# A change to a kernel

A Trainium2 kernel in raw Bass. Each change is traced through the code before it is run; then its result is given, and at the end why.

## The inputs

The reference program's inputs, by name, type and shape:

~~~text
L0_attn_hidden_states: float32 [8, 512, 128]
L0_attn_Wq: float32 [128, 128]
L0_attn_bq: float32 [128]
L0_attn_Wk: float32 [128, 128]
L0_attn_bk: float32 [128]
L0_attn_Wv: float32 [128, 128]
L0_attn_bv: float32 [128]
L0_attn_Wo: float32 [128, 128]
L0_attn_bo: float32 [128]
L0_attn_lambda_q1: float32 [16]
L0_attn_lambda_k1: float32 [16]
L0_attn_lambda_q2: float32 [16]
L0_attn_lambda_k2: float32 [16]
L0_attn_ln_w: float32 [128]
L0_attn_ln_b: float32 [128]
L0_ffn_W1: float32 [8, 128, 512]
L0_ffn_b1: float32 [8, 512]
L0_ffn_W2: float32 [8, 512, 128]
L0_ffn_b2: float32 [8, 128]
~~~

## The kernel

This version passes the check below. Parts that the changes do not touch are left out, as marked.

~~~python
import concourse.bass as bass
from concourse import mybir
from contextlib import ExitStack
F32 = mybir.dt.float32
BF16 = mybir.dt.bfloat16
I32 = mybir.dt.int32
ALU = mybir.AluOpType
ACT = mybir.ActivationFunctionType
AX = mybir.AxisListType
P = 128
B, S, D = 8, 512, 128
HEADS, HD = 8, 16
HALF = HEADS // 2
C = S // P
NT = B * C
EXP = 8
FF = 4 * D
FC = FF // P
FT = NT + (EXP * (P - 1)) // P
LAM_INIT = 0.8
OUT_SCALE = 1.0 - LAM_INIT
EPS = 1e-5
SCALE = 1.0 / HD ** 0.5
PARTS = 3
Q_PART = [0, 1, 2, 0, 1, 0]
K_PART = [0, 0, 0, 1, 1, 2]
MAX_ROW = len(Q_PART) * HD
KROWS = MAX_ROW + PARTS
VW = 32
STK = 3
PR = 8
T_B2, T_W1, T_B1 = 0, D, D + FF
TW = D + FF + FC
LAG = 24
LN_GROUPS = ((0, 1), (1, 3), (3, 6), (6, 8))
POOL_NORM = (6, 7)
STATS_AT = (-60, -59, -58, -57, -56, -54, -52, -50)
SHIFT_AT = (-58.5, -55.5, -51, -49)
NORM_AT = (-58, -55.4, -55.3, -50.9, -50.8, -48.5, -48.6, -48.3)
FOLD_QK_AT = -61
QKV_AT = (-57.9, 4, 40, 72, 104, 136, 168, 200)
FIRST_PROJECT = (-51.5, -51.4)
FIRST_SPLIT = (-49.8, -48.9)
FIRST_STACK = (-48.88, -48.87, -48.86, -48.85)
ROUTE_AT = (-47, -46, -40.5)
TOKENS_AT = -45
ROWS_AT = (-44, -43.9, -43.8, -43.7)
INVERT_AT = -40
W2_AT = -48.35
B1_AT = -49.45
TABLE_AT = -46
FFN_FIRST = 6.0
FFN_PACE = 5.3
H1, D0, D1 = 1.01, 3.3, 3.85
TT = 1.5
EXP_OFF, PV_OFF = 0.2, 3.5
GATHER_PACE = 3.9
Z_SLACK = 4
FOLD_AT = 9
GATE_STEPS = 4
POOL_FINISH = (5, 6)
DVE_FINISH = tuple(b for b in range(B) if b not in POOL_FINISH)
FINISH_AT = (8.1, 8.2, 12.1, 12.2, 14.5, 8.1, 8.2, 18)
ROW_GROUPS = 4
RING = 3
WB = 3
XS = 3
def schedule():
    steps = []
    def at(time, *step):
        steps.append((time, len(steps), step))
    for b in range(B):
# ... lines 73 to 75 left out
        qkv = QKV_AT[b]
        at(qkv, "transpose_x", b)
        for i in range(2):
            at(qkv + 3 + 4 * i if b else FIRST_PROJECT[i], "project", b, i)
            at(qkv + 5 + 4 * i if b else FIRST_SPLIT[i], "split", b, i)
        at(32 * b + LAG - 27.8 if b else FOLD_AT + 7.2, "values", b)
        for j in range(4):
            at(qkv + (9.5, 11, 14, 15.5)[j] if b else FIRST_STACK[j], "stack", b, j)
# ... lines 84 to 102 left out
    at(W2_AT + 0.01, "ones")
# ... lines 104 to 106 left out
    at(TABLE_AT, "table")
# ... lines 108 to 116 left out
        at(t - TT, "turn_tile", f)
# ... lines 118 to 126 left out
    last = 32 * B + LAG
# ... lines 128 to 131 left out
def gated_attention_moe(nc, x, wq, bq, wk, bk, wv, bv, wo, bo, lq1, lk1, lq2, lk2,
                        ln_w, ln_b, w1, b1, w2, b2, out):
    steps = schedule()
    uses, fills = {}, {}
    for s in steps:
        if s == ("route", 1) or s[0] in ("invert", "transpose_x", "project", "values", "turn_max", "turn_o", "turn_z",
                                         "project_o", "bias_o", "b1", "turn_tile", "down_first", "hidden"):
# ... lines 139 to 145 left out
    xn_rows = nc.dram_tensor("xn_rows", (NT * P, D), F32, kind="Internal").ap()
    sorted_y = nc.dram_tensor("sorted_y", (FT * P, D), F32, kind="Internal").ap()
    ctx = ExitStack()
    with ctx:
        def sb(name, shape, dt=F32):
            return ctx.enter_context(nc.sbuf_tensor(name, shape, dt))
        def bank(name):
            return ctx.enter_context(nc.psum_tensor(name, [P, 512], F32))
        def sem(name):
            return ctx.enter_context(nc.semaphore(name))
        ident = sb("ident", [P, P])
        before = sb("before", [P, P])
        ones = sb("ones", [P, P])
        iota_bf = sb("iota_bf", [P, P], BF16)
        row_of = sb("row_of", [P, 1])
        iota = sb("iota", [P, 40])
# ... lines 162 to 164 left out
        wv_sb = sb("wv_sb", [P, D])
        wo_sb = sb("wo_sb", [P, D])
        wqk = sb("wqk", [P, 2, D])
        qk_bias = sb("qk_bias", [P, 2])
        bv_sb = sb("bv_sb", [P, D])
        bo_sb = sb("bo_sb", [P, D])
        lams = sb("lams", [P, 4, HD])
# ... lines 172 to 175 left out
        lnw_sb = sb("lnw_sb", [P, 1])
        lnb_sb = sb("lnb_sb", [P, 1])
# ... lines 178 to 182 left out
        table = sb("table", [P, (EXP + 1) * TW])
        w2_sb = sb("w2_sb", [P, (EXP + 1) * FF])
# ... lines 185 to 191 left out
        xT = sb("xT", [P, 2, S])
        parts = sb("parts", [P, 2, PARTS, S], BF16)
        rest = sb("rest", [P, 2, S])
        qs = sb("qs", [P, STK, HEADS, S], BF16)
        ks = sb("ks", [P, STK, HEADS, S], BF16)
# ... lines 197 to 202 left out
        ones_bf = sb("ones_bf", [PARTS, S], BF16)
        b1_rows = sb("b1_rows", [EXP * FC, P])
        probs = sb("probs", [P, PR, S])
        oT = sb("oT", [P, 2, S])
# ... lines 207 to 217 left out
        v01 = sb("v01", [P, NT])
        v_abs = sb("v_abs", [P, NT])
        n_abs = sb("n_abs", [P, NT])
        sign = sb("sign", [P, NT])
        h = sb("h", [P, NT])
        wrap = sb("wrap", [P, 3, NT])
        count = sb("count", [P, EXP])
        tiles_of = sb("tiles_of", [P, EXP])
        tile_end = sb("tile_end", [P, EXP])
        tile_base = sb("tile_base", [P, EXP])
# ... lines 228 to 231 left out
        texp = sb("texp", [P, FT], I32)
# ... lines 233 to 236 left out
        pair = sb("pair", [P, WB, 2 * TW])
        x_again = table[:, 0:NT * D].rearrange("p (t d) -> p t d", d=D)
        hT = sb("hT", [P, 2, 2 * FC, P])
        work = hT[:, :, :, :].rearrange("p a k n -> p (a k n)")
        cmp = work[:, 0:512]
        onehot = work[:, 512:768].rearrange("p (e t) -> p e t", e=EXP)
# ... lines 243 to 263 left out
        small_loaded = sem("small_loaded")
        expert_loaded = sem("expert_loaded")
        w2_loaded = sem("w2_loaded")
        shift_ready = sem("shift_ready")
        b1_loaded = sem("b1_loaded")
        lam_dots = sem("lam_dots")
# ... lines 270 to 275 left out
        table_ready = sem("table_ready")
# ... lines 277 to 281 left out
        shared_filled = sem("shared_filled")
        counts_read = sem("counts_read")
        xT_ready = sem("xT_ready")
        high_ready = sem("high_ready")
        rest_ready = sem("rest_ready")
        mid_ready = sem("mid_ready")
        low_ready = sem("low_ready")
        stacked = [sem(f"stacked{i}") for i in range(STK)]
# ... lines 290 to 318 left out
        pair_loaded = [sem(f"pair_loaded{i}") for i in range(WB)]
# ... lines 320 to 332 left out
        def row(ap):
            return ap.rearrange("(a n) -> a n", a=1)
        SMALL = 6
        def finish(eng, ops, b, link):
            eng.wait_ge(gate_ready, b * GATE_STEPS // B + 1)
            eng.wait_ge(x_reloaded[b], 16)
            eng.wait_ge(s_ready, b + 1)
            tok = slice(C * b, C * b + C)
            link(ops.tensor_tensor(s_sb[:, tok, :], s_sb[:, tok, :], yg[:, tok, :], ALU.mult))
            return ops.tensor_tensor(s_sb[:, tok, :], s_sb[:, tok, :], x_again[:, tok, :], ALU.add)
        @block.sync
        def _(sp):
            def load_x(b):
                sp.dma_start(xin[:, C * b:C * b + C, :], x_v[b]).then_inc(x_loaded[b], 16)
# ... lines 347 to 349 left out
            w2_tab = w2_sb[:, :].rearrange("p (e c n) -> p e c n", c=FC, n=D)
            for half in range(2):
                pick = slice(EXP // 2 * half, EXP // 2 * (half + 1))
                sp.dma_start(tab[:, pick, T_W1:T_W1 + FF],
                             w1[pick].rearrange("e d n -> d e n")).then_inc(expert_loaded, 16)
            sp.dma_start(tab[:, EXP, T_W1:T_W1 + FF], w1[0]).then_inc(expert_loaded, 16)
            sp.dma_start(tab[:, 0:EXP, T_B2:T_B2 + D],
                         b2.unsqueeze(0).to_broadcast([P, EXP, D])).then_inc(expert_loaded, 16)
            sp.dma_start(tab[:, EXP, T_B2:T_B2 + D], b2[0:1].to_broadcast([P, D])).then_inc(expert_loaded, 16)
            sp.dma_start(wv_sb[:, :], wv).then_inc(small_loaded, 16)
            sp.dma_start(bv_sb[:, :], row(bv).to_broadcast([P, D])).then_inc(small_loaded, 16)
            sp.dma_start(wo_sb[:, :], wo).then_inc(small_loaded, 16)
            sp.dma_start(bo_sb[:, :], row(bo).to_broadcast([P, D])).then_inc(small_loaded, 16)
            sp.dma_start(lnw_sb[:, :], ln_w.rearrange("(p a) -> p a", a=1)).then_inc(small_loaded, 16)
            sp.dma_start(lnb_sb[:, :], ln_b.rearrange("(p a) -> p a", a=1)).then_inc(small_loaded, 16)
            def stack(queue, b, j):
                i, half = divmod(j, 2)
                dst, order = ((qs, Q_PART), (ks, K_PART))[i]
                for blk in range(3 * half, 3 * half + 3):
                    queue.dma_start(dst[blk * HD:(blk + 1) * HD, b % STK, :, :],
                                    parts[:, i, order[blk], :]).then_inc(stacked[b % STK], 16)
            for s in steps:
                kind = s[0]
                if kind == "stack":
                    b, j = s[1:]
                    sp.wait_ge(low_ready, 2 * b + j // 2 + 1)
                    if b >= STK:
                        sp.wait_ge(exp_done, 32 * (b - STK + 1))
                    stack(sp, b, j)
                elif kind == "store_xn":
# ... lines 380 to 383 left out
                elif kind == "ones":
                    sp.wait_ge(dve_consts, 1)
                    for slot_b in range(STK):
                        sp.dma_start(ks[MAX_ROW:KROWS, slot_b, :, :],
                                     ones_bf[:, :].unsqueeze(1).to_broadcast([PARTS, HEADS, S])).then_inc(ones_stacked, 16)
                elif kind == "load_w2":
                    for e in range(EXP):
                        sp.dma_start(w2_tab[:, e, :, :],
                                     w2[e].rearrange("(c p) n -> p c n", p=P)).then_inc(w2_loaded, 16)
                    sp.dma_start(w2_tab[:, EXP, :, :],
                                 w2[0].rearrange("(c p) n -> p c n", p=P)).then_inc(w2_loaded, 16)
# ... lines 395 to 400 left out
                elif kind == "load_tile":
                    f = s[1]
                    if f == 0:
                        sp.wait_ge(texp_ready, 1)
                        sp.wait_ge(inverse_ready, 1)
                        sp.wait_ge(table_ready, 1)
                        sp.wait_ge(b1_ready, 1)
                    if f >= WB:
                        sp.wait_ge(y_ready, f - WB + 1)
                    e = sp.value_load(texp[0:1, f:f + 1], min_val=0, max_val=EXP - 1)
                    sp.dma_start(pair[:, f % WB, :], table[:, bass.ds(e * TW, 2 * TW)]).then_inc(pair_loaded[f % WB], 16)
# ... lines 412 to 429 left out
        def _(pool):
            chain = [0]
            def link(ins):
                chain[0] += 1
                ins.then_inc(pool_chain, 1)
                pool.wait_ge(pool_chain, chain[0])
# ... lines 436 to 443 left out
            g.memset(neg_half[:, :], -0.5).then_inc(consts_ready, 1)
# ... lines 445 to 449 left out
            for s in steps:
# ... lines 451 to 465 left out
                elif kind == "table":
                    pool.wait_ge(expert_loaded, 16 * 5)
                    tab = table[:, :].rearrange("p (e w) -> p e w", e=EXP + 1)
                    g.tensor_tensor(tab[:, 0:EXP, T_B2:T_B2 + D], tab[:, 0:EXP, T_B2:T_B2 + D],
                                    tab[:, 1:EXP + 1, T_B2:T_B2 + D], ALU.add).then_inc(table_ready, 1)
                elif kind == "load_tile":
# ... lines 472 to 477 left out
                    pool.indirect_dma_start(
                        xs[:, f % XS, :], None, xn_rows,
                        bass.IndirectOffsetOnAxis(ap=inverse[:, f:f + 1], axis=0)).then_inc(tile_loaded[f % XS], 16)
                elif kind == "split" and s[1] == 0:
                    i = s[2]
                    pool.wait_ge(mid_ready, i + 1)
                    g.tensor_tensor(parts[:, i, 2, :], rest[:, i, :], parts[:, i, 1, :],
                                    ALU.subtract).then_inc(low_ready, 1)
                elif kind == "split" and s[1] >= 2:
                    b, i = s[1:]
                    n = 2 * b + i
                    pool.wait_ge(rest_ready, n + 1)
                    if b >= 1:
                        pool.wait_ge(stacked[(b - 1) % STK], 12 * 16 * ((b - 1) // STK + 1))
                    g.tensor_copy(parts[:, i, 1, :], rest[:, i, :]).then_inc(mid_ready, 1)
                    pool.wait_ge(mid_ready, n + 1)
                    g.tensor_tensor(parts[:, i, 2, :], rest[:, i, :], parts[:, i, 1, :],
                                    ALU.subtract).then_inc(low_ready, 1)
# ... lines 496 to 516 left out
        def _(act):
# ... lines 518 to 520 left out
            for i, vec in enumerate((bq, bk)):
                act.dma_start(qk_bias[:, i:i + 1], vec.rearrange("(h d) -> d h", d=HD),
                              allow_slow_non_contiguous=True).then_inc(qk_loaded, 16)
            act.dma_start(lams[:, 0, :], row(lq1).to_broadcast([P, HD])).then_inc(lam_dots, 16)
            act.dma_start(lams[:, 1, :], row(lq2).to_broadcast([P, HD])).then_inc(lam_dots, 16)
            act.dma_start(lams[:, 2, :], row(lk1).to_broadcast([P, HD])).then_inc(lam_dots, 16)
            act.dma_start(lams[:, 3, :], row(lk2).to_broadcast([P, HD])).then_inc(lam_dots, 16)
            act.dma_start(b1_rows[:, :], b1.rearrange("e (c p) -> (e c) p", p=P)).then_inc(b1_loaded, 16)
            for s in steps:
# ... lines 530 to 537 left out
                elif kind == "transpose_x" and s[1] == 0:
                    act.wait_ge(shared_filled, fills[s])
                    a.activation(xT[:, 0, :], shared[:, :], ACT.Copy).then_inc(xT_ready, 1)
                elif kind == "norm" and s[1] not in POOL_NORM:
                    b = s[1]
                    act.wait_ge(shift_ready, 1 + [b >= end for _, end in LN_GROUPS].index(False))
                    for t in range(C * b, C * b + C):
                        last = a.activation(xn[:, t, :], xin[:, t, :], ACT.Identity,
# ... lines 546 to 550 left out
                elif kind == "project":
# ... lines 552 to 555 left out
                    if b >= 1:
                        act.wait_ge(stacked[(b - 1) % STK], 12 * 16 * ((b - 1) // STK + 1))
                    a.activation(parts[:, i, 0, :], shared[:, :], ACT.Identity,
                                 bias=qk_bias[:, i:i + 1]).then_inc(high_ready, 1)
                elif kind == "split" and s[1] < 2:
                    b, i = s[1:]
                    act.wait_ge(rest_ready, 2 * b + i + 1)
                    a.activation(parts[:, i, 1, :], rest[:, i, :], ACT.Copy).then_inc(mid_ready, 1)
                elif kind == "exp":
                    n = s[1]
                    act.wait_ge(exp_filled, n + 1)
                    if n >= PR:
                        act.wait_ge(pv_done, (n - PR) // 4 + 1)
# ... lines 569 to 597 left out
        def _(dve):
            v = nc.vector
            chain = [0]
            def link(ins):
                chain[0] += 1
                ins.then_inc(dve_chain, 1)
                dve.wait_ge(dve_chain, chain[0])
# ... lines 605 to 624 left out
            def count_groups():
# ... lines 626 to 631 left out
                c3 = cmp[:, 0:NT * 15].rearrange("p (t k) -> p t k", k=15)
                link(v.tensor_tensor(c3, v_abs[:, :].unsqueeze(2).to_broadcast([P, NT, 15]),
                                     iota[:, 1:16].unsqueeze(1).to_broadcast([P, NT, 15]), ALU.is_ge))
                link(v.tensor_reduce(n_abs[:, :], c3, AX.X, ALU.add))
                link(v.tensor_scalar(sign[:, :], v01[:, :], 0.0, 2.0, ALU.is_ge, ALU.mult))
                link(v.scalar_tensor_tensor(h[:, :], sign[:, :], -1.0, n_abs[:, :], ALU.add, ALU.mult))
                v.tensor_scalar(wrap[:, 0, :], h[:, :], 0.0, 8.0, ALU.is_lt, ALU.mult)
                v.tensor_scalar(wrap[:, 1, :], h[:, :], -8.0, 8.0, ALU.is_lt, ALU.mult)
                link(v.tensor_scalar(wrap[:, 2, :], h[:, :], 8.0, -8.0, ALU.is_ge, ALU.mult))
                for i in range(3):
                    link(v.tensor_tensor(h[:, :], h[:, :], wrap[:, i, :], ALU.add))
                link(v.tensor_tensor(onehot[:, :, :], h[:, :].unsqueeze(1).to_broadcast([P, EXP, NT]),
                                     iota[:, 0:EXP].unsqueeze(2).to_broadcast([P, EXP, NT]), ALU.is_equal))
                v.tensor_reduce(count[:, :], onehot[:, :, :], AX.X, ALU.add).then_inc(count_ready, 1)
                flat = work[:, 768:1024]
                link(v.tensor_tensor_scan(flat, work[:, 512:768], zeros,
                                          0.0, ALU.add, ALU.add))
                v.tensor_tensor(seen[:, :, :], seen[:, :, :], onehot[:, :, :], ALU.subtract).then_inc(seen_ready, 1)
            def make_slots(fill, shared):
                dve.wait_ge(shared_filled, fill)
                c2 = cmp[:, 0:EXP * NT].rearrange("p (e k) -> p e k", k=NT)
                link(v.tensor_scalar(tile_base[:, :], shared[:, EXP:2 * EXP], 1.0 / P, None, ALU.mult))
                link(v.tensor_tensor(c2, tile_base[:, :].unsqueeze(2).to_broadcast([P, EXP, NT]),
                                     iota[:, 0:NT].unsqueeze(1).to_broadcast([P, EXP, NT]), ALU.is_gt))
                link(v.tensor_reduce(tiles_of[:, :], c2, AX.X, ALU.add))
                link(v.tensor_tensor_scan(tile_end[:, :], tiles_of[:, :], zeros[:, 0:EXP], 0.0, ALU.add, ALU.add))
                link(v.tensor_tensor(tile_base[:, :], tile_end[:, :], tiles_of[:, :], ALU.subtract))
                v.scalar_tensor_tensor(base[:, :], tile_base[:, :], float(P), shared[:, 0:EXP],
                                       ALU.mult, ALU.add).then_inc(counts_read, 1)
                dve.wait_ge(counts_read, 1)
                dve.wait_ge(seen_ready, 1)
                link(v.tensor_tensor(base[:, :], base[:, :], seen[:, :, 0], ALU.subtract))
                link(v.tensor_tensor(seen[:, :, :], seen[:, :, :],
                                     base[:, :].unsqueeze(2).to_broadcast([P, EXP, NT]), ALU.add))
                link(v.tensor_tensor(seen[:, :, :], seen[:, :, :], onehot[:, :, :], ALU.mult))
                link(v.tensor_reduce(slot_f[:, :], seen[:, :, :].rearrange("p e t -> p t e"), AX.X, ALU.add))
                v.tensor_copy(slot[:, :], slot_f[:, :]).then_inc(slots_ready, 1)
                dve.wait_ge(slots_ready, 1)
                v.tensor_scalar(slot_row_i, slot[:, :], P - 1, None, ALU.bitwise_and)
                link(v.tensor_scalar(slot_tile_i, slot[:, :], 7, None, ALU.logical_shift_right))
                v.tensor_copy(slot_row, slot_row_i)
                v.tensor_copy(slot_tile, slot_tile_i).then_inc(slots_split, 1)
            def find_tokens():
                dve.wait_ge(slots_split, 1)
                link(v.tensor_tensor(in_tile, slot_tile.unsqueeze(2).to_broadcast([P, NT, FT]),
                                     iota_bf[:, 0:FT].unsqueeze(1).to_broadcast([P, NT, FT]), ALU.is_equal))
                v.tensor_tensor(token[:, :, 0, :], in_tile,
                                iota_bf[:, 0:NT].unsqueeze(2).to_broadcast([P, NT, FT]), ALU.mult)
                v.tensor_scalar(token[:, :, 1, :], in_tile, row_of[:, 0:1], None, ALU.mult).then_inc(token_ready, 1)
            def find_rows(q):
                for t in range(NT // ROW_GROUPS * q, NT // ROW_GROUPS * (q + 1)):
                    last = v.tensor_scalar(at_row[:, t, :], iota_bf[:, :], slot_row[:, t:t + 1], None, ALU.is_equal)
                last.then_inc(at_row_ready, 1)
            def tile_experts():
                c1 = cmp[:, 0:FT * (EXP - 1)].rearrange("p (f e) -> p f e", e=EXP - 1)
                link(v.tensor_tensor(c1, iota[:, 0:FT].unsqueeze(2).to_broadcast([P, FT, EXP - 1]),
                                     tile_base[:, 1:EXP].unsqueeze(1).to_broadcast([P, FT, EXP - 1]), ALU.is_ge))
                link(v.tensor_reduce(texp_f[:, :], c1, AX.X, ALU.add))
                v.tensor_copy(texp[:, :], texp_f[:, :]).then_inc(texp_ready, 1)
            for s in steps:
# ... lines 692 to 704 left out
                elif kind == "shift":
# ... lines 706 to 710 left out
                    v.scalar_tensor_tensor(shift[:, tok], mv[:, tok, 0], -1.0, rstd[:, tok],
                                           ALU.mult, ALU.mult).then_inc(shift_ready, 1)
                elif kind == "transpose_x" and s[1] >= 1:
                    b = s[1]
                    dve.wait_ge(shared_filled, fills[s])
                    if b >= 2:
                        dve.wait_ge(shared_filled, fills[("values", b - 2)])
                    v.tensor_copy(xT[:, b % 2, :], shared[:, :]).then_inc(xT_ready, 1)
                elif kind == "project":
                    b, i = s[1:]
                    dve.wait_ge(high_ready, 2 * b + i + 1)
                    if b >= 1:
                        dve.wait_ge(low_ready, 2 * b + i - 1)
                    v.scalar_tensor_tensor(rest[:, i, :], shared[:, :], qk_bias[:, i:i + 1], parts[:, i, 0, :],
                                           ALU.add, ALU.subtract).then_inc(rest_ready, 1)
                elif kind == "split" and s[1] == 1:
                    b, i = s[1:]
                    dve.wait_ge(mid_ready, 2 * b + i + 1)
                    v.tensor_tensor(parts[:, i, 2, :], rest[:, i, :], parts[:, i, 1, :],
                                    ALU.subtract).then_inc(low_ready, 1)
# ... lines 731 to 835 left out
                elif kind == "turn_tile":
# ... lines 837 to 861 left out
        def _(pe):
            t = nc.tensor
            def free(use):
                if use >= RING:
                    pe.wait_ge(*reader[use - RING])
            reader = {}
            for s, use in uses.items():
                kind = s[0]
                reader[use] = {
                    "transpose_x": lambda: (xT_ready, s[1] + 1),
                    "project": lambda: (rest_ready, 2 * s[1] + s[2] + 1),
# ... lines 873 to 881 left out
                    "turn_tile": lambda: (xsT_ready, s[1] + 1),
# ... lines 883 to 886 left out
            pe.wait_ge(consts_ready, 1)
            for s in steps:
# ... lines 889 to 901 left out
                elif kind == "project":
# ... lines 903 to 907 left out
                    free(uses[s])
                    t.matmul(shared[:, :], wqk[:, i, :], xT[:, b % 2, :], start=True, stop=True).then_inc(shared_filled, 1)
                elif kind == "values":
                    b = s[1]
# ... lines 912 to 1002 left out
                elif kind == "turn_tile":
# ... lines 1004 to 1018 left out
                elif kind in ("down_first", "down"):
# ... lines 1020 to 1022 left out
                    if f == 0 and half == 0:
                        pe.wait_ge(w2_loaded, 16 * (EXP + 1))
                    e = pe.value_load(texp[0:1, f:f + 1], min_val=0, max_val=EXP - 1)
                    w2_at = [pe.snap(e * FF + k * D) for k in ks_of]
                    pe.wait_ge(hid_ready[half], f + 1)
                    if half == 0:
                        free(uses[s])
                    for k in ks_of:
                        last = t.matmul(shared[:, 0:D], hT[:, f % 2, k, :], w2_sb[:, bass.ds(w2_at[k - FC * half], D)],
# ... lines 1032 to 1034 left out
_INS = ["L0_attn_hidden_states", "L0_attn_Wq", "L0_attn_bq", "L0_attn_Wk", "L0_attn_bk", "L0_attn_Wv", "L0_attn_bv",
        "L0_attn_Wo", "L0_attn_bo", "L0_attn_lambda_q1", "L0_attn_lambda_k1", "L0_attn_lambda_q2",
        "L0_attn_lambda_k2", "L0_attn_ln_w", "L0_attn_ln_b", "L0_ffn_W1", "L0_ffn_b1", "L0_ffn_W2", "L0_ffn_b2"]
_OUTS = [((8, 512, 128), "float32")]
def kernel(**inputs):
# ... lines 1040 to 1045 left out
    for name in _INS:
        a = _np.ascontiguousarray(inputs[name])
        arrays[f"in_{name}_dram"] = a
        args.append(nc.dram_tensor(f"in_{name}_dram", a.shape, _mybir.dt.from_np(a.dtype), kind="ExternalInput").ap())
    for i, (shape, dtype) in enumerate(_OUTS):
        dt = _mybir.dt.from_np(_np.dtype(dtype))
        args.append(nc.dram_tensor(f"out_{i}_dram", shape, dt, kind="ExternalOutput").ap())
# ... lines 1053 to 1056 left out
~~~

## The check

Each version is built for the chip and then run in the instruction-level simulator with its race detector on. The run must end, and the outputs must be finite and agree with the reference within bounds. A version can fail by a data race, a semaphore race, a deadlock, NaN or inf, wrong values, a read of memory that it has not written, or a refusal by the build. The simulator fills memory that was never written with NaN and refuses most reads of bytes that still belong to an earlier tile.

## Change 1, to the kernel above

~~~diff
--- before.py
+++ after.py
@@ -34,21 +34,25 @@
 LAG = 24
 LN_GROUPS = ((0, 1), (1, 3), (3, 6), (6, 8))
 POOL_NORM = (6, 7)
-STATS_AT = (-60, -59, -58, -57, -56, -54, -52, -50)
-SHIFT_AT = (-58.5, -55.5, -51, -49)
-NORM_AT = (-58, -55.4, -55.3, -50.9, -50.8, -48.5, -48.6, -48.3)
+STATS_AT = (-60, -59, -58, -57, -56, -55, -54, -52)
+SHIFT_AT = (-58.5, -56.5, -53, -50)
+NORM_AT = (-58, -56.4, -55.2, -48, -47.9, -47.8, -49, -48.9)
 FOLD_QK_AT = -61
 QKV_AT = (-57.9, 4, 40, 72, 104, 136, 168, 200)
-FIRST_PROJECT = (-51.5, -51.4)
-FIRST_SPLIT = (-49.8, -48.9)
-FIRST_STACK = (-48.88, -48.87, -48.86, -48.85)
+PEELED = (0,)
+PROJECT_AT = ((-55.9, -55.6),)
+PEEL_AT = (((-55.5, -55.3), (-55.4, -55.25)),)
+STACK_AT = (((-55.58, -55.45, -55.28), (-55.57, -55.35, -55.2)),)
+B2_AT = -47.5
 ROUTE_AT = (-47, -46, -40.5)
 TOKENS_AT = -45
 ROWS_AT = (-44, -43.9, -43.8, -43.7)
 INVERT_AT = -40
-W2_AT = -48.35
-B1_AT = -49.45
-TABLE_AT = -46
+W2_AT = -47.2
+B1_AT = -51
+W1_LAST_AT = -47.6
+SMALL_AT = -47.4
+ONES_AT = -47.1
 FFN_FIRST = 6.0
 FFN_PACE = 5.3
 H1, D0, D1 = 1.01, 3.3, 3.85
@@ -76,11 +80,18 @@
         qkv = QKV_AT[b]
         at(qkv, "transpose_x", b)
         for i in range(2):
-            at(qkv + 3 + 4 * i if b else FIRST_PROJECT[i], "project", b, i)
-            at(qkv + 5 + 4 * i if b else FIRST_SPLIT[i], "split", b, i)
+            if b in PEELED:
+                at(PROJECT_AT[b][i], "project", b, i)
+                for k in (1, 2):
+                    at(PEEL_AT[b][i][k - 1], "peel", b, i, k)
+                for k in range(PARTS):
+                    at(STACK_AT[b][i][k], "stack_part", b, i, k)
+            else:
+                at(qkv + 3 + 4 * i, "project", b, i)
+                at(qkv + 5 + 4 * i, "split", b, i)
         at(32 * b + LAG - 27.8 if b else FOLD_AT + 7.2, "values", b)
-        for j in range(4):
-            at(qkv + (9.5, 11, 14, 15.5)[j] if b else FIRST_STACK[j], "stack", b, j)
+        for j in range(0 if b in PEELED else 4):
+            at(qkv + (9.5, 11, 14, 15.5)[j], "stack", b, j)
         for n in range(32 * b, 32 * b + 32):
             at(n, "score", n)
             at(n + LAG + EXP_OFF, "exp", n)
@@ -100,11 +111,14 @@
         at(SHIFT_AT[g], "shift", g)
     at(FOLD_QK_AT, "fold_qk")
     at(W2_AT, "load_w2")
-    at(W2_AT + 0.01, "ones")
+    at(ONES_AT, "ones")
+    at(W1_LAST_AT, "load_w1_last")
+    at(SMALL_AT, "load_small")
+    for i in range(2):
+        at(B2_AT + 0.01 * i, "b2", i)
     at(FOLD_AT, "fold")
     at(FOLD_AT + 5.1, "bias_o")
     at(B1_AT, "b1")
-    at(TABLE_AT, "table")
     for i in range(3):
         at(ROUTE_AT[i], "route", i)
     at(TOKENS_AT, "tokens")
@@ -135,7 +149,7 @@
     uses, fills = {}, {}
     for s in steps:
         if s == ("route", 1) or s[0] in ("invert", "transpose_x", "project", "values", "turn_max", "turn_o", "turn_z",
-                                         "project_o", "bias_o", "b1", "turn_tile", "down_first", "hidden"):
+                                         "project_o", "bias_o", "b1", "b2", "peel", "turn_tile", "down_first", "hidden"):
             uses[s] = len(set(uses.values()))
         elif s[0] == "down":
             uses[s] = uses[("down_first", s[1])]
@@ -200,9 +214,11 @@
         max_rest = sb("max_rest", [P, 2, 16])
         max_rows = sb("max_rows", [PARTS * 16, 2, P], BF16)
         ident_bf = sb("ident_bf", [P, P], BF16)
+        minus_bf = sb("minus_bf", [P, P], BF16)
         ones_bf = sb("ones_bf", [PARTS, S], BF16)
         b1_rows = sb("b1_rows", [EXP * FC, P])
         probs = sb("probs", [P, PR, S])
+        b2_rows = probs[0:2, 0:2, :].rearrange("p a n -> p (a n)")
         oT = sb("oT", [P, 2, S])
         inv_sum = sb("inv_sum", [P, C * HALF])
         attn = sb("attn", [P, 2, C, D])
@@ -220,7 +236,6 @@
         n_abs = sb("n_abs", [P, NT])
         sign = sb("sign", [P, NT])
         h = sb("h", [P, NT])
-        wrap = sb("wrap", [P, 3, NT])
         count = sb("count", [P, EXP])
         tiles_of = sb("tiles_of", [P, EXP])
         tile_end = sb("tile_end", [P, EXP])
@@ -239,6 +254,9 @@
         hT = sb("hT", [P, 2, 2 * FC, P])
         work = hT[:, :, :, :].rearrange("p a k n -> p (a k n)")
         cmp = work[:, 0:512]
+        whole_i = cmp[:, 64:64 + NT].bitcast(I32)
+        over = cmp[:, 96:96 + NT]
+        full_i = cmp[:, 128:128 + EXP].bitcast(I32)
         onehot = work[:, 512:768].rearrange("p (e t) -> p e t", e=EXP)
         seen = work[:, 768:1024].rearrange("p (e t) -> p e t", e=EXP)
         zeros = work[:, 1024:1024 + EXP * NT]
@@ -266,6 +284,7 @@
         w2_loaded = sem("w2_loaded")
         shift_ready = sem("shift_ready")
         b1_loaded = sem("b1_loaded")
+        b2_loaded = sem("b2_loaded")
         lam_dots = sem("lam_dots")
         lam_exps = sem("lam_exps")
         folded = sem("folded")
@@ -347,21 +366,14 @@
             for b in range(B):
                 load_x(b)
             tab = table[:, :].rearrange("p (e w) -> p e w", e=EXP + 1)
-            w2_tab = w2_sb[:, :].rearrange("p (e c n) -> p e c n", c=FC, n=D)
             for half in range(2):
                 pick = slice(EXP // 2 * half, EXP // 2 * (half + 1))
                 sp.dma_start(tab[:, pick, T_W1:T_W1 + FF],
                              w1[pick].rearrange("e d n -> d e n")).then_inc(expert_loaded, 16)
-            sp.dma_start(tab[:, EXP, T_W1:T_W1 + FF], w1[0]).then_inc(expert_loaded, 16)
-            sp.dma_start(tab[:, 0:EXP, T_B2:T_B2 + D],
-                         b2.unsqueeze(0).to_broadcast([P, EXP, D])).then_inc(expert_loaded, 16)
-            sp.dma_start(tab[:, EXP, T_B2:T_B2 + D], b2[0:1].to_broadcast([P, D])).then_inc(expert_loaded, 16)
-            sp.dma_start(wv_sb[:, :], wv).then_inc(small_loaded, 16)
-            sp.dma_start(bv_sb[:, :], row(bv).to_broadcast([P, D])).then_inc(small_loaded, 16)
-            sp.dma_start(wo_sb[:, :], wo).then_inc(small_loaded, 16)
-            sp.dma_start(bo_sb[:, :], row(bo).to_broadcast([P, D])).then_inc(small_loaded, 16)
-            sp.dma_start(lnw_sb[:, :], ln_w.rearrange("(p a) -> p a", a=1)).then_inc(small_loaded, 16)
-            sp.dma_start(lnb_sb[:, :], ln_b.rearrange("(p a) -> p a", a=1)).then_inc(small_loaded, 16)
+            for i, e in ((0, 0), (1, 1)):
+                sp.dma_start(b2_rows[i:i + 1, 0:(EXP - e) * D], b2[e:EXP].rearrange("(a e) d -> a (e d)", a=1)).then_inc(b2_loaded, 16)
+            sp.dma_start(b2_rows[1:2, (EXP - 1) * D:EXP * D], b2[0:1]).then_inc(b2_loaded, 16)
+            sp.dma_start(b1_rows[:, :], b1.rearrange("e (c p) -> (e c) p", p=P)).then_inc(b1_loaded, 16)
             def stack(queue, b, j):
                 i, half = divmod(j, 2)
                 dst, order = ((qs, Q_PART), (ks, K_PART))[i]
@@ -376,6 +388,27 @@
                     if b >= STK:
                         sp.wait_ge(exp_done, 32 * (b - STK + 1))
                     stack(sp, b, j)
+                elif kind == "stack_part":
+                    b, i, k = s[1:]
+                    sp.wait_ge((high_ready, mid_ready, low_ready)[k], 2 * b + i + 1)
+                    dst, order = ((qs, Q_PART), (ks, K_PART))[i]
+                    for blk in range(len(order)):
+                        if order[blk] == k:
+                            sp.dma_start(dst[blk * HD:(blk + 1) * HD, b % STK, :, :],
+                                         parts[:, i, k, :]).then_inc(stacked[b % STK], 16)
+                elif kind == "load_w1_last":
+                    sp.dma_start(tab[:, EXP, T_W1:T_W1 + FF], w1[0]).then_inc(expert_loaded, 16)
+                elif kind == "load_small":
+                    sp.dma_start(lams[:, 0, :], row(lq1).to_broadcast([P, HD])).then_inc(lam_dots, 16)
+                    sp.dma_start(lams[:, 1, :], row(lq2).to_broadcast([P, HD])).then_inc(lam_dots, 16)
+                    sp.dma_start(lams[:, 2, :], row(lk1).to_broadcast([P, HD])).then_inc(lam_dots, 16)
+                    sp.dma_start(lams[:, 3, :], row(lk2).to_broadcast([P, HD])).then_inc(lam_dots, 16)
+                    sp.dma_start(wv_sb[:, :], wv).then_inc(small_loaded, 16)
+                    sp.dma_start(bv_sb[:, :], row(bv).to_broadcast([P, D])).then_inc(small_loaded, 16)
+                    sp.dma_start(wo_sb[:, :], wo).then_inc(small_loaded, 16)
+                    sp.dma_start(bo_sb[:, :], row(bo).to_broadcast([P, D])).then_inc(small_loaded, 16)
+                    sp.dma_start(lnw_sb[:, :], ln_w.rearrange("(p a) -> p a", a=1)).then_inc(small_loaded, 16)
+                    sp.dma_start(lnb_sb[:, :], ln_b.rearrange("(p a) -> p a", a=1)).then_inc(small_loaded, 16)
                 elif kind == "store_xn":
                     b = s[1]
                     sp.wait_ge(xn_ready[b], 1)
@@ -386,12 +419,6 @@
                     for slot_b in range(STK):
                         sp.dma_start(ks[MAX_ROW:KROWS, slot_b, :, :],
                                      ones_bf[:, :].unsqueeze(1).to_broadcast([PARTS, HEADS, S])).then_inc(ones_stacked, 16)
-                elif kind == "load_w2":
-                    for e in range(EXP):
-                        sp.dma_start(w2_tab[:, e, :, :],
-                                     w2[e].rearrange("(c p) n -> p c n", p=P)).then_inc(w2_loaded, 16)
-                    sp.dma_start(w2_tab[:, EXP, :, :],
-                                 w2[0].rearrange("(c p) n -> p c n", p=P)).then_inc(w2_loaded, 16)
                 elif kind == "turn_max":
                     grp = s[1]
                     b, g2 = divmod(grp, 2)
@@ -403,7 +430,8 @@
                     if f == 0:
                         sp.wait_ge(texp_ready, 1)
                         sp.wait_ge(inverse_ready, 1)
-                        sp.wait_ge(table_ready, 1)
+                        sp.wait_ge(expert_loaded, 16 * 3)
+                        sp.wait_ge(table_ready, 2)
                         sp.wait_ge(b1_ready, 1)
                     if f >= WB:
                         sp.wait_ge(y_ready, f - WB + 1)
@@ -441,6 +469,7 @@
             link(g.affine_select(out=before[:, :], in_=ones[:, :], compare_op=ALU.is_gt, fill=0.0,
                                  base=0, pattern=[[1, P]], channel_multiplier=-1))
             g.tensor_copy(ident_bf[:, :], ident[:, :])
+            g.tensor_scalar(minus_bf[:, :], ident[:, :], -1.0, None, ALU.mult)
             g.memset(neg_half[:, :], -0.5).then_inc(consts_ready, 1)
             link(g.iota(iota_i, pattern=[[1, P]], base=0, channel_multiplier=0))
             g.tensor_copy(iota_bf[:, :], iota_i)
@@ -463,11 +492,6 @@
                         last = g.tensor_scalar(xn[:, t, :], xin[:, t, :], rstd[:, t:t + 1], shift[:, t:t + 1],
                                                ALU.mult, ALU.add)
                     last.then_inc(xn_ready[b], 1)
-                elif kind == "table":
-                    pool.wait_ge(expert_loaded, 16 * 5)
-                    tab = table[:, :].rearrange("p (e w) -> p e w", e=EXP + 1)
-                    g.tensor_tensor(tab[:, 0:EXP, T_B2:T_B2 + D], tab[:, 0:EXP, T_B2:T_B2 + D],
-                                    tab[:, 1:EXP + 1, T_B2:T_B2 + D], ALU.add).then_inc(table_ready, 1)
                 elif kind == "load_tile":
                     f = s[1]
                     if f == 0:
@@ -478,17 +502,11 @@
                     pool.indirect_dma_start(
                         xs[:, f % XS, :], None, xn_rows,
                         bass.IndirectOffsetOnAxis(ap=inverse[:, f:f + 1], axis=0)).then_inc(tile_loaded[f % XS], 16)
-                elif kind == "split" and s[1] == 0:
-                    i = s[2]
-                    pool.wait_ge(mid_ready, i + 1)
-                    g.tensor_tensor(parts[:, i, 2, :], rest[:, i, :], parts[:, i, 1, :],
-                                    ALU.subtract).then_inc(low_ready, 1)
-                elif kind == "split" and s[1] >= 2:
+                elif kind == "split":
                     b, i = s[1:]
                     n = 2 * b + i
-                    pool.wait_ge(rest_ready, n + 1)
-                    if b >= 1:
-                        pool.wait_ge(stacked[(b - 1) % STK], 12 * 16 * ((b - 1) // STK + 1))
+                    pool.wait_ge(rest_ready, n + 1 - 2 * len(PEELED))
+                    pool.wait_ge(stacked[(b - 1) % STK], 12 * 16 * ((b - 1) // STK + 1))
                     g.tensor_copy(parts[:, i, 1, :], rest[:, i, :]).then_inc(mid_ready, 1)
                     pool.wait_ge(mid_ready, n + 1)
                     g.tensor_tensor(parts[:, i, 2, :], rest[:, i, :], parts[:, i, 1, :],
@@ -521,11 +539,7 @@
             for i, vec in enumerate((bq, bk)):
                 act.dma_start(qk_bias[:, i:i + 1], vec.rearrange("(h d) -> d h", d=HD),
                               allow_slow_non_contiguous=True).then_inc(qk_loaded, 16)
-            act.dma_start(lams[:, 0, :], row(lq1).to_broadcast([P, HD])).then_inc(lam_dots, 16)
-            act.dma_start(lams[:, 1, :], row(lq2).to_broadcast([P, HD])).then_inc(lam_dots, 16)
-            act.dma_start(lams[:, 2, :], row(lk1).to_broadcast([P, HD])).then_inc(lam_dots, 16)
-            act.dma_start(lams[:, 3, :], row(lk2).to_broadcast([P, HD])).then_inc(lam_dots, 16)
-            act.dma_start(b1_rows[:, :], b1.rearrange("e (c p) -> (e c) p", p=P)).then_inc(b1_loaded, 16)
+            w2_tab = w2_sb[:, :].rearrange("p (e c n) -> p e c n", c=FC, n=D)
             for s in steps:
                 kind = s[0]
                 shared = ring[uses[s] % RING] if s in uses else None
@@ -535,9 +549,21 @@
                         last = a.activation(wqk[:, i, :].rearrange("p (d h) -> p h d", d=HD),
                                             w[:, :].rearrange("p (h d) -> p h d", d=HD), ACT.Copy)
                     last.then_inc(qk_folded, 1)
-                elif kind == "transpose_x" and s[1] == 0:
+                elif kind == "load_w2":
+                    for e in range(EXP):
+                        act.dma_start(w2_tab[:, e, :, :],
+                                      w2[e].rearrange("(c p) n -> p c n", p=P)).then_inc(w2_loaded, 16)
+                    act.dma_start(w2_tab[:, EXP, :, :],
+                                  w2[0].rearrange("(c p) n -> p c n", p=P)).then_inc(w2_loaded, 16)
+                elif kind == "b2":
+                    i = s[1]
                     act.wait_ge(shared_filled, fills[s])
-                    a.activation(xT[:, 0, :], shared[:, :], ACT.Copy).then_inc(xT_ready, 1)
+                    tab = table[:, :].rearrange("p (e w) -> p e w", e=EXP + 1)
+                    a.activation(tab[:, FC * i:FC * (i + 1), T_B2:T_B2 + D],
+                                 shared[:, :].rearrange("p (e d) -> p e d", d=D), ACT.Copy).then_inc(table_ready, 1)
+                elif kind == "transpose_x" and s[1] in PEELED:
+                    act.wait_ge(shared_filled, fills[s])
+                    a.activation(xT[:, s[1], :], shared[:, :], ACT.Copy).then_inc(xT_ready, 1)
                 elif kind == "norm" and s[1] not in POOL_NORM:
                     b = s[1]
                     act.wait_ge(shift_ready, 1 + [b >= end for _, end in LN_GROUPS].index(False))
@@ -557,10 +583,11 @@
                         act.wait_ge(stacked[(b - 1) % STK], 12 * 16 * ((b - 1) // STK + 1))
                     a.activation(parts[:, i, 0, :], shared[:, :], ACT.Identity,
                                  bias=qk_bias[:, i:i + 1]).then_inc(high_ready, 1)
-                elif kind == "split" and s[1] < 2:
-                    b, i = s[1:]
-                    act.wait_ge(rest_ready, 2 * b + i + 1)
-                    a.activation(parts[:, i, 1, :], rest[:, i, :], ACT.Copy).then_inc(mid_ready, 1)
+                elif kind == "peel":
+                    b, i, k = s[1:]
+                    act.wait_ge(shared_filled, fills[s])
+                    a.activation(parts[:, i, k, :], shared[:, :], ACT.Identity,
+                                 bias=qk_bias[:, i:i + 1]).then_inc((mid_ready, low_ready)[k - 1], 1)
                 elif kind == "exp":
                     n = s[1]
                     act.wait_ge(exp_filled, n + 1)
@@ -629,17 +656,15 @@
                 link(v.tensor_tensor(two, two, shift[:, :].unsqueeze(2).to_broadcast([P, NT, 2]), ALU.add))
                 link(v.tensor_tensor(v01[:, :], two[:, :, 0], two[:, :, 1], ALU.add))
                 link(v.scalar_tensor_tensor(v_abs[:, :], v01[:, :], -1.0, v01[:, :], ALU.mult, ALU.max))
-                c3 = cmp[:, 0:NT * 15].rearrange("p (t k) -> p t k", k=15)
-                link(v.tensor_tensor(c3, v_abs[:, :].unsqueeze(2).to_broadcast([P, NT, 15]),
-                                     iota[:, 1:16].unsqueeze(1).to_broadcast([P, NT, 15]), ALU.is_ge))
-                link(v.tensor_reduce(n_abs[:, :], c3, AX.X, ALU.add))
-                link(v.tensor_scalar(sign[:, :], v01[:, :], 0.0, 2.0, ALU.is_ge, ALU.mult))
+                link(v.tensor_copy(whole_i, v_abs[:, :]))
+                v.tensor_scalar(sign[:, :], v01[:, :], 0.0, 2.0, ALU.is_ge, ALU.mult)
+                link(v.tensor_copy(n_abs[:, :], whole_i))
+                link(v.tensor_tensor(over, n_abs[:, :], v_abs[:, :], ALU.is_gt))
+                link(v.tensor_tensor(n_abs[:, :], n_abs[:, :], over, ALU.subtract))
                 link(v.scalar_tensor_tensor(h[:, :], sign[:, :], -1.0, n_abs[:, :], ALU.add, ALU.mult))
-                v.tensor_scalar(wrap[:, 0, :], h[:, :], 0.0, 8.0, ALU.is_lt, ALU.mult)
-                v.tensor_scalar(wrap[:, 1, :], h[:, :], -8.0, 8.0, ALU.is_lt, ALU.mult)
-                link(v.tensor_scalar(wrap[:, 2, :], h[:, :], 8.0, -8.0, ALU.is_ge, ALU.mult))
-                for i in range(3):
-                    link(v.tensor_tensor(h[:, :], h[:, :], wrap[:, i, :], ALU.add))
+                link(v.tensor_copy(whole_i, h[:, :]))
+                link(v.tensor_scalar(whole_i, whole_i, EXP - 1, None, ALU.bitwise_and))
+                link(v.tensor_copy(h[:, :], whole_i))
                 link(v.tensor_tensor(onehot[:, :, :], h[:, :].unsqueeze(1).to_broadcast([P, EXP, NT]),
                                      iota[:, 0:EXP].unsqueeze(2).to_broadcast([P, EXP, NT]), ALU.is_equal))
                 v.tensor_reduce(count[:, :], onehot[:, :, :], AX.X, ALU.add).then_inc(count_ready, 1)
@@ -649,11 +674,10 @@
                 v.tensor_tensor(seen[:, :, :], seen[:, :, :], onehot[:, :, :], ALU.subtract).then_inc(seen_ready, 1)
             def make_slots(fill, shared):
                 dve.wait_ge(shared_filled, fill)
-                c2 = cmp[:, 0:EXP * NT].rearrange("p (e k) -> p e k", k=NT)
-                link(v.tensor_scalar(tile_base[:, :], shared[:, EXP:2 * EXP], 1.0 / P, None, ALU.mult))
-                link(v.tensor_tensor(c2, tile_base[:, :].unsqueeze(2).to_broadcast([P, EXP, NT]),
-                                     iota[:, 0:NT].unsqueeze(1).to_broadcast([P, EXP, NT]), ALU.is_gt))
-                link(v.tensor_reduce(tiles_of[:, :], c2, AX.X, ALU.add))
+                link(v.tensor_scalar(tile_base[:, :], shared[:, EXP:2 * EXP], P - 1.0, None, ALU.add))
+                link(v.tensor_copy(full_i, tile_base[:, :]))
+                link(v.tensor_scalar(full_i, full_i, 7, None, ALU.logical_shift_right))
+                link(v.tensor_copy(tiles_of[:, :], full_i))
                 link(v.tensor_tensor_scan(tile_end[:, :], tiles_of[:, :], zeros[:, 0:EXP], 0.0, ALU.add, ALU.add))
                 link(v.tensor_tensor(tile_base[:, :], tile_end[:, :], tiles_of[:, :], ALU.subtract))
                 v.scalar_tensor_tensor(base[:, :], tile_base[:, :], float(P), shared[:, 0:EXP],
@@ -710,24 +734,18 @@
                     dve.wait_ge(stats_ready, end)
                     v.scalar_tensor_tensor(shift[:, tok], mv[:, tok, 0], -1.0, rstd[:, tok],
                                            ALU.mult, ALU.mult).then_inc(shift_ready, 1)
-                elif kind == "transpose_x" and s[1] >= 1:
+                elif kind == "transpose_x" and s[1] not in PEELED:
                     b = s[1]
                     dve.wait_ge(shared_filled, fills[s])
                     if b >= 2:
                         dve.wait_ge(shared_filled, fills[("values", b - 2)])
                     v.tensor_copy(xT[:, b % 2, :], shared[:, :]).then_inc(xT_ready, 1)
-                elif kind == "project":
+                elif kind == "project" and s[1] not in PEELED:
                     b, i = s[1:]
                     dve.wait_ge(high_ready, 2 * b + i + 1)
-                    if b >= 1:
-                        dve.wait_ge(low_ready, 2 * b + i - 1)
+                    dve.wait_ge(low_ready, 2 * b + i - 1)
                     v.scalar_tensor_tensor(rest[:, i, :], shared[:, :], qk_bias[:, i:i + 1], parts[:, i, 0, :],
                                            ALU.add, ALU.subtract).then_inc(rest_ready, 1)
-                elif kind == "split" and s[1] == 1:
-                    b, i = s[1:]
-                    dve.wait_ge(mid_ready, 2 * b + i + 1)
-                    v.tensor_tensor(parts[:, i, 2, :], rest[:, i, :], parts[:, i, 1, :],
-                                    ALU.subtract).then_inc(low_ready, 1)
                 elif kind == "values":
                     b = s[1]
                     dve.wait_ge(shared_filled, fills[s])
@@ -869,7 +887,10 @@
                 kind = s[0]
                 reader[use] = {
                     "transpose_x": lambda: (xT_ready, s[1] + 1),
-                    "project": lambda: (rest_ready, 2 * s[1] + s[2] + 1),
+                    "project": lambda: ((high_ready, 2 * s[1] + s[2] + 1) if s[1] in PEELED else
+                                        (rest_ready, 2 * (s[1] - len(PEELED)) + s[2] + 1)),
+                    "peel": lambda: ((mid_ready, low_ready)[s[3] - 1], 2 * s[1] + s[2] + 1),
+                    "b2": lambda: (table_ready, s[1] + 1),
                     "values": lambda: (va_ready, s[1] + 1),
                     "turn_max": lambda: (max_turned, s[1] + 1),
                     "b1": lambda: (b1_ready, 1),
@@ -884,6 +905,7 @@
                     "down": lambda: (y_ready, s[1] + 1),
                     "hidden": lambda: (hid_ready[s[2]], s[1] + 1),
                 }[kind]()
+            w2_of = {}
             pe.wait_ge(consts_ready, 1)
             for s in steps:
                 kind = s[0]
@@ -907,6 +929,21 @@
                         pe.wait_ge(xT_ready, b + 1)
                     free(uses[s])
                     t.matmul(shared[:, :], wqk[:, i, :], xT[:, b % 2, :], start=True, stop=True).then_inc(shared_filled, 1)
+                elif kind == "peel":
+                    b, i, k = s[1:]
+                    free(uses[s])
+                    t.matmul(shared[:, :], wqk[:, i, :], xT[:, b % 2, :], start=True, stop=False)
+                    for part in range(k):
+                        pe.wait_ge((high_ready, mid_ready)[part], 2 * b + i + 1)
+                        last = t.matmul(shared[:, :], minus_bf[:, :], parts[:, i, part, :],
+                                        start=False, stop=(part == k - 1))
+                    last.then_inc(shared_filled, 1)
+                elif kind == "b2":
+                    i = s[1]
+                    pe.wait_ge(b2_loaded, 16 * 3)
+                    free(uses[s])
+                    t.matmul(shared[:, :], ones[0:2, :], b2_rows[:, FF * i:FF * (i + 1)],
+                             start=True, stop=True).then_inc(shared_filled, 1)
                 elif kind == "values":
                     b = s[1]
                     if b == 0:
@@ -1016,19 +1053,19 @@
                         last = t.matmul(shared[:, c * P:(c + 1) * P], pair[:, f % WB, o:o + P], xsT[:, f % 2, :],
                                         start=True, stop=True)
                     last.then_inc(shared_filled, 1)
+                    if j == 1:
+                        w2_of[f] = pe.snap(pe.value_load(texp[0:1, f:f + 1], min_val=0, max_val=EXP - 1) * FF)
                 elif kind in ("down_first", "down"):
                     f = s[1]
                     half = int(kind == "down")
                     ks_of = range(FC * half, FC * (half + 1))
                     if f == 0 and half == 0:
                         pe.wait_ge(w2_loaded, 16 * (EXP + 1))
-                    e = pe.value_load(texp[0:1, f:f + 1], min_val=0, max_val=EXP - 1)
-                    w2_at = [pe.snap(e * FF + k * D) for k in ks_of]
                     pe.wait_ge(hid_ready[half], f + 1)
                     if half == 0:
                         free(uses[s])
                     for k in ks_of:
-                        last = t.matmul(shared[:, 0:D], hT[:, f % 2, k, :], w2_sb[:, bass.ds(w2_at[k - FC * half], D)],
+                        last = t.matmul(shared[:, 0:D], hT[:, f % 2, k, :], w2_sb[:, bass.ds(w2_of[f] + k * D, D)],
                                         start=(k == 0), stop=(k == 2 * FC - 1))
                     if half == 1:
                         last.then_inc(shared_filled, 1)
~~~

### Trace

1. Hunks in order.
- Constants move stats, shifts, norms, W2 and b1, and add `PEELED`, `PEEL_AT`, `STACK_AT`, `B2_AT`.
- `schedule()` gives batch 0 `peel` and `stack_part` steps, and adds `load_w1_last`, `load_small` and `b2`.
- `uses` gains `b2` and `peel`.
- `minus_bf` is new (256 B per partition), `wrap` (384 B) goes, and `b2_rows` aliases `probs[0:2, 0:2, :]`.
- `whole_i`, `over` and `full_i` alias `cmp`; `b2_loaded` is new.
- SP: b2 rows and b1 load early, w1[0] and the small tensors load later, and both old `T_B2` loads go. `load_tile` waits for `expert_loaded` 48 and `table_ready` 2.
- Pool: `table` goes, and every split for b>=1 lands here.
- ACT: loads w2, copies b2 into the table, and writes the peeled parts.
- DVE: floor, modulo and ceiling go through int32; batch 0 project and batch 1 split go.
- PE: new readers, `peel`, `b2`, and `w2_of` taken in hidden.

2. Batch 0 order by time: project i0 -55.9, i1 -55.6; peel (0,1) -55.5, (1,1) -55.4, (0,2) -55.3, (1,2) -55.25. ACT therefore takes `high_ready` to 1, 2, then `mid_ready` 1, 2, then `low_ready` 1, 2. Each `stack_part` waits for `2 * b + i + 1` of its own semaphore, at a time after its producer. No crossed wait appears.

3. Does the ring let PE overwrite a bank that ACT still reads? Transpose is use 0, the projects 1 and 2, the peels 3 to 6. Use 3 waits for xT 1, use 4 for high 1, use 5 for high 2, use 6 for mid 1. Use 7 (b1) waits for mid 2, and the two b2 uses wait for low 1 and low 2. For batch 0 DVE no longer reads the project bank, so `high_ready` covers its only reader. For b=1 the reader is `rest_ready` 1 and 2, which are DVE's first two increments.

4. Is the peel arithmetic right? PE starts with `wqk` times xT, then adds `minus_bf` times high, and for k=2 times mid. ACT adds the bias afterwards, giving q+bias-high, then minus mid. Only the first matmul has start=True, so the bank's written bits stay set for the later ones, as the Trainium skill's PSUM page describes. PE waits for high and mid before reading each part. `minus_bf` is written on Pool before the memset that increments `consts_ready`, which PE awaits.

5. Stack counts: Q_PART holds three 0s, two 1s and one 2, and K_PART the same, so there are 12 DMAs and `stacked[0]` = 192. That meets the b=1 wait `12 * 16 * 1`.

6. Split for b=1 on Pool, n=2, waits `rest_ready` 1 and `stacked[0]` 192. The latter follows SP's waits for both batch 0 mids and lows, so Pool's third increments come after ACT's two. DVE writes `rest[:, i]` for b=2, i=0 after `low_ready` 3, which is Pool's read of (1,0). For b=1 there was no earlier use of `rest`. Closed.

7. xT slot 0 is read by the peels and rewritten for b=2 only after `fills[("values", 0)]`, which comes later on PE than every peel. Closed by that wait.

8. The b2 rows: row 0 gets 1024 values b2[0..7]; row 1 gets b2[1..7] in 0:896 and b2[0] in 896:1024. That is three DMAs, and `b2_loaded` 48 matches. The matmul has K=2, N=512, one bank, and start partition 0 for both operands. ACT writes entries 4i to 4i+3 with b2[e]+b2[e+1]. The alias with `probs` is first overwritten by exp 0 at 24.2 on ACT, after ACT itself waited for both b2 fills. Closed.

9. Router: `tensor_copy` to int32 may truncate or round; `over` subtracts 1 when it went above, so floor results either way. With `sign` 0 or 2, h = ±n; the AND with 7 maps -1 to 7, as the wrap did. The unlinked `sign` op precedes linked ops on the same in-order queue. Columns 64:96, 96:128 and 128:136 are disjoint. Where `two` lies is left out. Ceiling: total+127 shifted right by 7, so 0 gives 0, 1 gives 1, 128 gives 1.

10. `w2_of[f]` is loaded in hidden j=1 at H1=1.01, before D0=3.3. The `pair` operand there must be loaded already, and SP loads it after `texp_ready`; the wait itself is left out. The largest offset is 7*512+7*128+128 = 4608, which equals the width of `w2_sb`. Closed.

11. Moved loads: w2 is 9 DMAs on ACT, and `w2_loaded` still waits 144. `expert_loaded` gets 2+1 = 48, and `load_tile` waits 48. `lams` arrives at -47.4; its readers are partly left out in fold, so nothing is claimed about them.

12. What happens to the bytes whose load was removed? The table has EXP+1 = 9 entries of TW = 128+512+4 = 644 columns. Before, `tab[:, EXP, T_B2:T_B2 + D]` was filled from b2[0:1]. Now ACT writes `T_B2` only for entries 0..7, and `load_w1_last` writes entry 8 from `T_W1` on. Columns 5152:5280 have no visible writer. `x_again` covers columns 0:4096 and does not reach them.

13. Is that range read? `sp.dma_start(pair[:, f % WB, :], table[:, bass.ds(e * TW, 2 * TW)])` with e=7 reads columns 4508:5796, which includes 5152:5280. e is the number of tile bases at or below f. For f=38, the last of FT=39 tiles, every base of experts 1..7 is at most 38, since the tiles in total number at most 39. An exception needs expert 7 to have no tile and its base to be 39. So e=7 is met on practically any input, at the latest by the last tile.

14. Does any compute use those 128 values? The table already holds the pair sum in the first entry, so the second entry's b2 in `pair` is presumably idle; the final values would not show it. The DMA itself still reads memory that the version never wrote. The check names such a read as a failure. Whether the simulator applies it to a DMA copy whose result is unused is the open point.

15. Weighing: semaphores, ring reuse and arithmetic close on the printed lines. The one fault is the DMA read of entry 8's b2 columns, reached on nearly any routing. It is forecast as a read of never-written memory, with real doubt because the copied bytes appear idle.

Verdict before the run: it reads memory that it has not written, or goes out of bounds (chance of passing: 46 in 100).

### Result

The version read memory that it had not written, or went out of bounds.

~~~text
RuntimeError: Attempt to read data for sbuf tensor table (id: 33) accessed memory that's partially uninitialized
~~~

## Trying a fix

Steps 12 and 13 found it: tensor `table` is partially uninitialized in columns 5152:5280, which the `pair` load for e=7 reads. The removed `tab[:, EXP, T_B2:T_B2 + D]` load set it off. A repair must write those bytes; restoring that load beside `load_w1_last` keeps the change's order.

~~~diff
--- before.py
+++ after.py
@@ -399,4 +399,5 @@
                 elif kind == "load_w1_last":
                     sp.dma_start(tab[:, EXP, T_W1:T_W1 + FF], w1[0]).then_inc(expert_loaded, 16)
+                    sp.dma_start(tab[:, EXP, T_B2:T_B2 + D], b2[0:1].to_broadcast([P, D])).then_inc(expert_loaded, 16)
                 elif kind == "load_small":
                     sp.dma_start(lams[:, 0, :], row(lq1).to_broadcast([P, HD])).then_inc(lam_dots, 16)
@@ -431,5 +432,5 @@
                         sp.wait_ge(texp_ready, 1)
                         sp.wait_ge(inverse_ready, 1)
-                        sp.wait_ge(expert_loaded, 16 * 3)
+                        sp.wait_ge(expert_loaded, 16 * 4)
                         sp.wait_ge(table_ready, 2)
                         sp.wait_ge(b1_ready, 1)
~~~

The restored DMA fills the missing 128 columns in all partitions, and the wait for 64 covers two W1 halves, the last W1 entry and this load. Its bytes meet neither the ACT writes to entries 0 to 7 nor `x_again`. No SBUF space is added. The remaining risk is a fault hidden behind the first: a left-out wait on `expert_loaded`, registers held by `w2_of`, or the int32 aliases in `cmp`. These weigh less than the closed fault. Chance of passing: 85 in 100.

The patched version passed the check.

The run confirms that restoring the load, with the matching count of 64, clears the fault; it does not show which DMA made the failing read (the patched version was not run on a chip). The patch cures the fault: the bytes are written before `load_tile` copies them. It gives up one part of the change, the removal of that broadcast load, and adds one DMA to SP's queue. The try says that a repair must write those bytes, which is too strong: another place to mend is the copy in `load_tile`, whose `2 * TW` width reaches b2 columns that appear idle, and a copy that leaves them out would also remove the read. Neither hunk was tested alone.

## Why change 1 failed

The deciding rule is that a version can fail by a read of memory that it never wrote; it comes from the check, and it holds for a DMA's source as well as for an operand of a computation. In the starting kernel the bytes had a writer because Pool's sum took entry 8's b2 as the neighbour of entry 7. The change moved that sum to PE and ACT, so the neighbour was no longer needed in `table`, but the width of the `pair` copy stayed.

Only the checker objects, as far as the printed lines show: the second b2 of a pair appears to feed no result, and a chip would have moved idle bytes (not run). The lines that take b2 from `pair` are left out, so this is inferred. If it holds, the patch changes no result: it gives defined values to bytes that only the copy reads.

The trace in hindsight. The forecast was right. Steps 12 and 13 decided it, and their numbers hold: FT = 32 + 1016//128 = 39 also recounts. The result bears on step 14's open point: the simulator refused a read of `table`, and the likely reader is the DMA into `pair`, so a DMA source counts even where the copied values appear idle. The patched version's pass agrees with this. Steps 9 and 10 rest partly on left-out lines (where `two` lies, the wait before `hidden`), as does step 11 for the readers of `lams`.

To carry over. When a change removes or replaces a writer of a tensor, list the bytes that still have a writer and compare them with every read that remains, DMA sources included, even where the copied values are never used. In a padded table, check the last, padding entry against the widest dynamic slice.
